# A change to a kernel

A Trainium2 kernel in raw Bass. Each change is traced through the code before it is run; then its result is given, and at the end why.

## The inputs

From the reference program:

~~~python
kernel_name = 'mk_hybrid_d2_jaxref_r8_5c1448'
~~~

The reference program's inputs, by name, type and shape:

~~~text
L0_attn_a_hidden_states: float32 [8, 256, 256]
L0_attn_a_q_a_w: float32 [192, 256]
L0_attn_a_q_a_ln_w: float32 [192]
L0_attn_a_q_b_w: float32 [3072, 192]
L0_attn_a_kv_a_w: float32 [128, 256]
L0_attn_a_kv_a_ln_w: float32 [64]
L0_attn_a_kv_b_w: float32 [4096, 64]
L0_attn_a_o_w: float32 [256, 2048]
L0_attn_b_Wq: float32 [256, 2048]
L0_attn_b_Wk: float32 [256, 2048]
L0_attn_b_Wv: float32 [256, 2048]
L0_attn_b_Wa: float32 [256, 16]
L0_attn_b_ba: float32 [16]
L0_attn_b_Wb: float32 [256, 16]
L0_attn_b_bb: float32 [16]
L0_attn_b_Wg: float32 [256, 2048]
L0_attn_b_Wo: float32 [2048, 256]
L0_attn_b_conv_q_w: float32 [2048, 1, 4]
L0_attn_b_conv_q_b: float32 [2048]
L0_attn_b_conv_k_w: float32 [2048, 1, 4]
L0_attn_b_conv_k_b: float32 [2048]
L0_attn_b_conv_v_w: float32 [2048, 1, 4]
L0_attn_b_conv_v_b: float32 [2048]
L0_attn_b_ln_w: float32 [128]
L0_attn_b_ln_b: float32 [128]
L0_ffn_weight: float32 [256, 256]
L0_ffn_bias: float32 [256]
L1_attn_a_Wq_a: float32 [256, 192]
L1_attn_a_q_norm_w: float32 [192]
L1_attn_a_Wq_b: float32 [192, 3072]
L1_attn_a_Wk_rope: float32 [256, 64]
L1_attn_a_Wkv_a: float32 [256, 64]
L1_attn_a_kv_norm_w: float32 [64]
L1_attn_a_Wkv_b: float32 [64, 4096]
L1_attn_a_Wo: float32 [2048, 256]
L1_attn_b_Wq: float32 [256, 256]
L1_attn_b_bq: float32 [256]
L1_attn_b_Wk: float32 [256, 256]
L1_attn_b_bk: float32 [256]
L1_attn_b_Wv: float32 [256, 256]
L1_attn_b_bv: float32 [256]
L1_attn_b_Wo: float32 [256, 256]
L1_attn_b_bo: float32 [256]
L1_ffn_ln1_w: float32 [256]
L1_ffn_ln2_w: float32 [256]
L1_ffn_Wq: float32 [256, 256]
L1_ffn_Wk: float32 [256, 256]
L1_ffn_Wv: float32 [256, 256]
L1_ffn_Wo: float32 [256, 256]
L1_ffn_A: float32 [256, 16]
L1_ffn_B: float32 [16, 1024]
L1_ffn_W_in_base: float32 [1024, 256]
L1_ffn_W_up_base: float32 [1024, 256]
L1_ffn_W_down: float32 [256, 1024]
~~~

## The kernel

This version passes the check below. Parts that the changes do not touch are left out, as marked.

~~~python
import concourse.bass as bass
from concourse import mybir
from collections import namedtuple
from contextlib import ExitStack
F32 = mybir.dt.float32
BF16 = mybir.dt.bfloat16
ALU = mybir.AluOpType
ACT = mybir.ActivationFunctionType
AX = mybir.AxisListType
P = 128
NB = 8
T = 256
# ... lines 13 to 20 left out
        self.sem = ctx.enter_context(nc.semaphore(name))
# ... lines 22 to 28 left out
class Core:
    def __init__(self, ctx, nc, ins):
# ... lines 31 to 34 left out
        self.ident = sb("ident", [P, P])
# ... lines 36 to 46 left out
        self.banks = ctx.enter_context(nc.psum_tensor("bank", [P, 8, 512], F32))
        self.bank = [self.banks[:, i] for i in range(8)]
# ... lines 49 to 81 left out
        self.core, self.ctx, self.name, self.prefix = core, ctx, name, prefix
# ... lines 83 to 95 left out
def load_inputs(core):
    nc, ins = core.nc, core.ins
    with nc.Block() as block:
        @block.sync
        def _(sp):
            sp.dma_start(core.x[:, 0], ins["x"][0]).then_inc(core.ready, 16)
            sp.dma_start(core.ident[:], ins["ident"][:]).then_inc(core.ready, 16)
            sp.dma_start(core.mask[:], ins["mask"][:]).then_inc(core.ready, 16)
        @block.vector
        def _(dve):
# ... lines 106 to 109 left out
            nc.vector.tensor_copy(core.ident_bf[:], core.ident[:])
# ... lines 111 to 149 left out
def transpose_tokens_pe(core, bank, src, ready, it):
    out = bank[:, :].rearrange("p (c t) -> p c t", c=KC)
    for t in range(NT):
        for c in range(KC):
            last = core.nc.tensor.transpose(out[:, c, t * P:(t + 1) * P], src[:, t, c * P:(c + 1) * P],
                                            core.ident[:])
# ... lines 156 to 158 left out
CL = 64
# ... lines 160 to 194 left out
        sem = lambda name: ctx.enter_context(nc.semaphore(name))
# ... lines 196 to 221 left out
        sem = lambda name: ctx.enter_context(nc.semaphore(name))
# ... lines 223 to 230 left out
Opening = namedtuple("Opening", [
    "overlay_end", "set_up_pool", "set_up_dve", "xnT_pe", "xnT_act", "ab_pe", "ab_raw_act",
    "ab_act", "ab_dve", "gates_sp", "alpha_sp", "project_pe", "evacuate_act", "taps_dve",
    "sigmoid_act", "silu", "decay_dve", "last_dve", "kk_pe", "nT_dve", "n_pe", "n_act"])
def mla_sublayer(core, g, tern, call, following, opening):
# ... lines 236 to 248 left out
    with ExitStack() as ctx:
# ... lines 250 to 360 left out
        def ternary_copy_act(act, b):
# ... lines 362 to 366 left out
            nc.scalar.copy(ternary_xnT(b)[:].rearrange("p c t -> p (c t)"), ternary_bank(b)[:, :])\
# ... lines 368 to 417 left out
        def query_weights_pe(pe, half):
            pe.wait_ge(g.queries_in, queries_in)
            for c in range(2):
                rows = (P, QL1)[c]
                for j in range(8):
                    h = half * 8 + j
                    last = nc.tensor.matmul(core.bank[1 + 2 * half + c][0:rows, j * CL:(j + 1) * CL],
# ... lines 425 to 427 left out
        def query_weights_dve(dve):
            for half in range(2):
                for c, dst in ((0, wq0), (1, wq1)):
                    rows = (P, QL1)[c]
                    dve.wait_ge(g.wq_in_psum, 4 * call + 2 * half + c + 1)
                    nc.vector.tensor_copy(
                        dst[0:rows, half * 8:half * 8 + 8, 0:CL],
                        core.bank[1 + 2 * half + c][0:rows].rearrange("p (h c) -> p h c", h=8))\
# ... lines 436 to 455 left out
        def output_weights_act(act):
            if after_attention:
                act.wait_ge(tern.weight_step, WEIGHT_STEPS)
            for n, bank in enumerate(OUT_BANKS):
                act.wait_ge(g.w_out_in_psum, 4 * call + n + 1)
                nc.scalar.copy(w_out[:, 2 * n:2 * n + 2].rearrange("p a b -> p (a b)"),
# ... lines 462 to 525 left out
        def prep_early_act(act, it):
# ... lines 527 to 529 left out
            nc.scalar.copy(core.xnT[:].rearrange("p c t -> p (c t)"), b_prep[:, :])\
                .then_inc(core.xnT_ready.sem, 1)
        def prep_lat_act(act, it, tiles):
            for t in tiles:
# ... lines 534 to 537 left out
                nc.scalar.copy(lat[:, t], b_prep[:, 0:LAT]).then_inc(g.lat_ready.sem, 1)
# ... lines 539 to 544 left out
        def prep_late_pe(pe, it):
# ... lines 546 to 549 left out
            for t in range(NT):
                nc.tensor.transpose(b_prep[:, t * P:(t + 1) * P], q_tok[:, t, 0:P], core.ident[:])
                last = nc.tensor.transpose(b_prep[:, T + t * P:T + (t + 1) * P], k_tok[:, t],
                                           core.ident[:])
            last.then_inc(g.latT_in_psum.sem, 1)
            for t in range(NT):
                last = nc.tensor.transpose(b_qT1[:, t * P:(t + 1) * P], q_tok[:, t, P:QL],
                                           core.ident[:])
            last.then_inc(g.latT_in_psum.sem, 1)
        def prep_late_act(act, it):
            half = (it + 1) % 2
            act.wait_ge(*g.latT_in_psum(it, 1))
            act.wait_ge(*g.scores_in_psum(it, 0))
            nc.scalar.copy(latT[:, half].rearrange("p a t -> p (a t)"), b_prep[:, :])\
                .then_inc(g.latT_ready.sem, 1)
            act.wait_ge(*g.latT_in_psum(it, 2))
            nc.scalar.copy(qT1[0:QL1, half], b_qT1).then_inc(g.latT_ready.sem, 1)
# ... lines 567 to 584 left out
        def rope_dve(dve, n):
# ... lines 586 to 591 left out
            for lo in (CL, CL + R // 2):
                rows, other = slice(lo, lo + 32), slice(lo ^ 32, (lo ^ 32) + 32)
# ... lines 594 to 604 left out
        def abs_act(act, n):
            act.wait_ge(*g.q_in_psum(0, n + 1))
            act.wait_ge(*g.scores_in_psum(0, 2 * n - 2))
            nc.scalar.copy(q[0:CL, n % 2].rearrange("p j t -> p (j t)"), b_q[0:CL, :])\
                .then_inc(g.q_abs_ready.sem, 1)
        def scores_pe(pe, n, j):
# ... lines 611 to 616 left out
            nc.tensor.matmul(out[:, 0:P], q[:, n % 2, j, 0:P], keys[:, 0:P], start=True, stop=True,
                             skip_group_check=True)
            nc.tensor.matmul(out[:, P:3 * P], q[:, n % 2, j, P:T], keys, start=False, stop=True,
                             skip_group_check=True).then_inc(g.scores_in_psum.sem, 1)
        def max_dve(dve, n, j):
# ... lines 622 to 624 left out
            for t, cols in enumerate((slice(0, P), slice(P, 3 * P))):
                last = masked_max_dve(core, probs[:, h % AHEAD, cols], b_s[j][:, cols], cols,
                                      nmax[:, h % AHEAD, t:t + 1])
            last.then_inc(g.max_ready.sem, 1)
        def exp_act(act, n, j):
# ... lines 630 to 633 left out
            for t, cols in enumerate((slice(0, P), slice(P, 3 * P))):
                own = probs[:, h % AHEAD, cols]
# ... lines 636 to 639 left out
        def transposes_pe(pe, n, j):
            h = 2 * n + j
            pe.wait_ge(*g.probsT_ready(0, h - 1))
            if n < PAIRS_ALL:
                pe.wait_ge(*g.probs_ready(0, h + 1))
                for b in range(3):
                    last = nc.tensor.transpose(b_pT[j][:, b * P:(b + 1) * P],
                                               probs[:, h % AHEAD, b * P:(b + 1) * P],
                                               core.ident[:])
            if n > 0:
                pe.wait_ge(*g.recip_spread(0, n))
                last = nc.tensor.transpose(b_pT[j][:, 3 * P:4 * P], wide_recip[:, (n - 1) % 2, j],
                                           core.ident[:])
            last.then_inc(g.probsT_in_psum.sem, 1)
        def transposed_act(act, n, j):
# ... lines 655 to 658 left out
            nc.scalar.copy(probsT[:, j, lo:hi], b_pT[j][:, lo:hi]).then_inc(g.probsT_ready.sem, 1)
# ... lines 660 to 670 left out
        def pv_pe(pe, n):
# ... lines 672 to 676 left out
            for j in range(2):
                nc.tensor.matmul(b_o[CL * j:CL * (j + 1), 0:T], values[:, it % 2, 0],
                                 probsT[:, j, 0:T], start=True, stop=False,
                                 tile_position=(0, CL * j), skip_group_check=True)
            for j in range(2):
                last = nc.tensor.matmul(b_o[CL * j:CL * (j + 1), P:T], values[:, it % 2, 1],
                                        probsT[:, j, T:3 * P], start=False, stop=True,
                                        tile_position=(0, CL * j), skip_group_check=True)
# ... lines 685 to 693 left out
        def project_out_pe(pe, n):
# ... lines 695 to 698 left out
            for t in range(NT):
                last = nc.tensor.matmul(b_y[:, t * D:(t + 1) * D], oT[:, n % 2, t * P:(t + 1) * P],
                                        w_out[:, p], start=(p == 0 and t == 0),
                                        stop=(p == PAIRS - 1), skip_group_check=True)
# ... lines 703 to 710 left out
        with nc.Block() as block:
# ... lines 712 to 876 left out
            def _(act):
# ... lines 878 to 887 left out
                for n in range(PAIRS_ALL + 1):
# ... lines 889 to 908 left out
                    if last_slot == PAIRS:
                        opening.ab_act(act, 0)
# ... lines 911 to 957 left out
                        ln_rstd_pool(core, pool, DELTA_AT)
                    if n == (NB - 1) * PAIRS + 1 and after_attention:
                        opening.set_up_pool(pool)
                    if ternary_in(it) is not None:
                        if p == 5:
                            ln_rstd_pool(core, pool, ternary_at(ternary_in(it)))
                        if p == 6:
                            ternary_bias_pool(pool, ternary_in(it))
                    spread_pool(pool, n)
                    pool.wait_ge(*g.recip_spread(0, n + 1))
                if after_attention:
                    opening.silu(pool, 0, 2)
                    opening.silu(pool, 0, 3)
                    ln_rstd_pool(core, pool, ternary_at(NB - 1))
                    opening.silu(pool, 0, 4)
                    ternary_bias_pool(pool, NB - 1)
        core.ln_ran(2 * NB + 1 if after_attention else 2 * NB)
        for s in g.prep + g.loop:
            s.ran(NB)
        g.probsT_in_psum.base += 2
        g.probsT_ready.base += 2
GH = 4
GROUPS = H // GH
CHUNKS = GROUPS * NT
# ... lines 982 to 988 stand in the diff
CONV = 6
KSCALE = 128 ** -0.5
MINUS_PLUS, PLUS_PLUS, TWICE = 0, HALF, 3 * HALF
class Delta:
    def __init__(self, ctx, core):
        sem = lambda name: ctx.enter_context(core.nc.semaphore(name))
        self.set_up = sem("d_set_up")
        self.ab_in_psum, self.ab_ready = sem("ab_in_psum"), sem("ab_ready")
        self.ab_raw = sem("ab_raw")
        self.beta_ready = sem("d_beta_ready")
        self.running_ready = sem("d_running_ready")
        self.gates_stored = sem("d_gates_stored")
        self.alpha_in = [sem("d_alpha0_in"), sem("d_alpha1_in")]
        self.running_in = sem("d_running_in")
        self.proj_in_psum, self.proj_out = sem("proj_in_psum"), sem("proj_out")
        self.tap_done, self.sigmoid_ready = sem("tap_done"), sem("sigmoid_ready")
        self.qkv_ready = sem("qkv_ready")
        self.decay_ready, self.last_ready = sem("decay_ready"), sem("d_last_ready")
        self.kk_in_psum, self.nT_ready = sem("kk_in_psum"), sem("nT_ready")
        self.qk_in_psum, self.pT_ready = sem("d_qk_in_psum"), sem("pT_ready")
        self.n_in_psum, self.n_ready = sem("n_in_psum"), sem("n_ready")
        self.v_in_psum, self.v_ready = sem("d_v_in_psum"), sem("d_v_ready")
# ... lines 1011 to 1016 stand in the diff
        self.ks_in_psum, self.rhs_ready = sem("ks_in_psum"), sem("rhs_ready")
        self.o_in_psum, self.o_stats, self.o_mv = sem("do_in_psum"), sem("o_stats"), sem("o_mv")
        self.o_var, self.o_rstd, self.o_normal = sem("o_var"), sem("o_rstd"), sem("o_normal")
        self.oT_in_psum, self.oT_affine = sem("doT_in_psum"), sem("oT_affine")
        self.og_ready, self.out_done = sem("og_ready"), sem("out_done")
def delta_weights(core, ctx):
    w = Weights(core, ctx, "d", "d_")
    HW = H * P
    w.k, w.q, w.v, w.g = (w.load(n, [P, KC, HW]) for n in ("wk", "wq", "wv", "wg"))
    w.o = w.load("wo", [P, H, D])
    w.a, w.b = w.load("wa", [P, KC, H]), w.load("wb", [P, KC, H])
    w.bias_a, w.bias_b = w.load("ba", [H, 1]), w.load("bb", [1, H])
    w.taps = w.load("taps", [P, 3, H, TAPS])
    w.tap_bias = w.load("tap_bias", [P, 3, H])
    w.ln_w, w.ln_b = w.load("o_w", [P, 1]), w.load("o_b", [P, 1])
    return w
def need(eng, sem, count):
    if count > 0:
        eng.wait_ge(sem, count)
def delta_sublayer(core, mla, tern, w):
    nc, ins = core.nc, core.ins
    with ExitStack() as ctx:
        g = Delta(ctx, core)
        w_k, w_q, w_v, w_g, w_o, w_a, w_b = w.k, w.q, w.v, w.g, w.o, w.a, w.b
# ... lines 1041 to 1053 left out
        signs = lay("d_signs", [P, 5 * HALF], BF16)
        alpha = [lay("d_alpha0", [P, GH, P])]
        decay = [lay("d_decay0", [P, GH, P + 1])]
        nT0, n0 = [lay("d_nT0", [P, GH, P])], [lay("d_n0", [P, GH, P])]
# ... lines 1058 to 1060 left out
        b_step, b_join = core.banks[:, 2:4], core.banks[:, 4:6]
# ... lines 1062 to 1072 left out
        def set_up_dve(dve):
            nc.vector.memset(running[:, 0:1], 1.0)
            for r in range(2):
                rows = slice(r * HALF, (r + 1) * HALF)
                for n, factor in enumerate((-1.0, 1.0, 1.0, 2.0, 2.0)):
                    nc.vector.tensor_scalar(signs[rows, n * HALF:(n + 1) * HALF],
                                            core.ident[rows, rows], factor, None, ALU.mult)
# ... lines 1080 to 1084 left out
        def xnT_act(act, b, rounds):
# ... lines 1086 to 1088 left out
            nc.scalar.copy(core.xnT[:].rearrange("p c t -> p (c t)"), b_proj[:, :])\
                .then_inc(core.xnT_ready.sem, 1)
        def ab_pe(pe, b):
# ... lines 1092 to 1095 left out
            need(pe, g.v_ready, b * CHUNKS - 2)
            need(pe, g.pT_ready, b * CHUNKS - 2)
# ... lines 1098 to 1107 left out
        def ab_raw_act(act):
            act.wait_ge(g.ab_in_psum, 1)
            nc.scalar.copy(alphaT[:], b_proj[0:H, 0:T])
            nc.scalar.copy(beta[:, 0].rearrange("p t h -> p (t h)"), b_proj[:, T:T + NT * H])\
                .then_inc(g.ab_raw, 1)
        def ab_act(act, b):
            if b == 0:
                w.wait(act)
                act.wait_ge(g.ab_raw, 1)
            else:
                act.wait_ge(g.ab_in_psum, b + 1)
            need(act, g.gates_stored, 32 * b)
            need(act, g.running_ready, b)
            need(act, g.pT_ready, (b - 1) * CHUNKS)
            need(act, g.last_ready, (b - 1) * GROUPS)
            own = beta[:, b % 2].rearrange("p t h -> p (t h)")
            nc.scalar.activation(alphaT[:], b_qk[0:H, 0:T] if b > 0 else alphaT[:], ACT.Sigmoid,
                                 bias=b_a[:])
            nc.scalar.activation(own, b_qk[:, T:T + NT * H] if b > 0 else own, ACT.Sigmoid)\
                .then_inc(g.ab_ready, 1)
# ... lines 1128 to 1141 left out
        def alpha_sp(sp, u):
            b, grp, c = u // CHUNKS, (u // 2) % GROUPS, u % 2
# ... lines 1144 to 1168 left out
        def evacuate_act(act, q):
# ... lines 1170 to 1186 left out
            nc.scalar.copy(wide(raw[:, r % 2]), b_proj[:, :]).then_inc(g.proj_out, 1)
# ... lines 1188 to 1223 left out
        def where(u):
            G, c = u // 2, u % 2
            return G, (G % GROUPS) * GH, c, G % 2, slice(c * P, (c + 1) * P)
        def decay_dve(dve, u):
# ... lines 1228 to 1232 left out
            for j in range(GH):
                last = nc.vector.tensor_tensor_scan(
                    decay[u % 2][:, j, 1:P + 1], alpha[u % 2][:, j], core.ident[:], 0.0,
                    ALU.mult, ALU.add)
            last.then_inc(g.decay_ready, 1)
        def last_dve(dve, u):
            G, h0, c, buf, tok = where(u)
            dve.wait_ge(g.decay_ready, u + 1)
            dve.wait_ge(g.ab_ready, u // CHUNKS + 1)
            need(dve, g.yw_ready, G - 1)
            nc.vector.tensor_tensor(last_w[:, buf], decay[u % 2][:, :, P],
                                    beta[:, (u // CHUNKS) % 2, 0, h0:h0 + GH], ALU.mult)\
# ... lines 1245 to 1248 left out
            need(pe, g.n_ready, u)
            need(pe, g.k_ready, u // 2)
            for j in range(GH):
                last = nc.tensor.matmul(b_kk[:, j * P:(j + 1) * P], kT[buf][:, j, tok],
                                        kT[buf][:, j, tok], start=True, stop=True)
            last.then_inc(g.kk_in_psum, 1)
        def nT_dve(dve, u):
            G, h0, c, buf, tok = where(u)
            dve.wait_ge(g.kk_in_psum, u + 1)
            dve.wait_ge(g.decay_ready, u + 1)
            dve.wait_ge(g.beta_ready, u // CHUNKS + 1)
            if u == 1:
                dve.wait_ge(g.set_up, 2)
            need(dve, g.step_in_psum, STEPS * (u - 2) + 1)
            for j in range(GH):
                last = nc.vector.scalar_tensor_tensor(
                    out=nT0[u % 2][:, j], in0=b_kk[:, j * P:(j + 1) * P],
                    scalar=nbeta[:, (u // CHUNKS) % 2, c, h0 + j:h0 + j + 1],
                    in1=decay[u % 2][:, j, 0:P], op0=ALU.mult, op1=ALU.mult)
            last.then_inc(g.nT_ready, 1)
        def n_pe(pe, u):
            pe.wait_ge(g.nT_ready, u + 1)
            for j in range(GH):
                last = nc.tensor.transpose(b_kk[:, j * P:(j + 1) * P], nT0[u % 2][:, j],
                                           core.ident[:])
# ... lines 1274 to 1280 stand in the diff
            need(pe, g.n_ready, min(u + 2, UNITS))
            for j in range(GH):
                last = nc.tensor.transpose(b_kk[:, j * P:(j + 1) * P], kT[buf][:, j, tok],
                                           core.ident[:])
            last.then_inc(g.k_in_psum, 1)
        def k_act(act, u):
            G = u // 2
            act.wait_ge(g.k_in_psum, G + 1)
            need(act, g.state_in_psum, G)
            nc.scalar.copy(wide(k_tok[:]), b_kk[:, :]).then_inc(g.k_ready, 1)
        opening = Opening(
            lay.next, set_up_pool, set_up_dve, xnT_pe, xnT_act, ab_pe, ab_raw_act, ab_act, ab_dve,
            gates_sp, alpha_sp, project_pe, evacuate_act, taps_dve, sigmoid_act, silu, decay_dve,
            last_dve, kk_pe, nT_dve, n_pe, n_act)
        mla_sublayer(core, mla, tern, 0, [w], opening)
        def sb(name, shape, dt=F32):
            return ctx.enter_context(nc.sbuf_tensor(f"d_{name}", shape, dt))
        sb("opened", [P, (lay.next - lay.base) // 4])
        acc = sb("acc", [P, 3, 2, T])
        alpha.append(sb("alpha1", [P, GH, P]))
        decay.append(sb("decay1", [P, GH, P + 1]))
        nT0.append(sb("nT1", [P, GH, P]))
        n0.append(sb("n1", [P, GH, P]))
        for halves, name in ((kT, "kT1"), (qT, "qT1"), (vT, "vT1"), (gT, "gT1")):
            halves.append(sb(name, [P, GH, T]))
# ... lines 1306 to 1308 left out
        corner = sb("corner", [P, 2, P])
        tT = sb("tT", [P, 2, GH, P])
# ... lines 1311 to 1315 left out
        def v_pe(pe, u):
# ... lines 1317 to 1319 left out
            if u % CHUNKS == CHUNKS - 2 and u + 2 < UNITS:
                pe.wait_ge(g.ab_ready, u // CHUNKS + 2)
            elif u == 0:
                pe.wait_ge(g.ab_ready, 1)
            for j in range(GH):
                last = nc.tensor.transpose(b_qk[:, j * P:(j + 1) * P], vT[buf][:, j, tok],
                                           core.ident[:])
            last.then_inc(g.v_in_psum, 1)
        def v_act(act, u):
# ... lines 1329 to 1331 left out
            nc.scalar.copy(wide(v_tok[:, u % 2]), b_qk[:, :]).then_inc(g.v_ready, 1)
# ... lines 1333 to 1338 left out
                                        qT[buf][:, j, tok], start=True, stop=True)
            last.then_inc(g.qk_in_psum, 1)
        def pT_dve(dve, u):
            G, h0, c, buf, tok = where(u)
            dve.wait_ge(g.qk_in_psum, u + 1)
            need(dve, g.o_in_psum, u - 1)
            for j in range(GH):
                last = nc.vector.scalar_tensor_tensor(
                    out=pT[:, u % 2, j], in0=b_qk[:, j * P:(j + 1) * P],
                    scalar=beta[:, (u // CHUNKS) % 2, c, h0 + j:h0 + j + 1],
                    in1=decay[u % 2][:, j, 1:P + 1], op0=ALU.mult, op1=ALU.mult)
            last.then_inc(g.pT_ready, 1)
        def kq_pool(pool, G):
            buf, tok = G % 2, slice(P, T)
            pool.wait_ge(g.running_in, 16 * (G + 1))
            pool.wait_ge(g.qkv_ready, G * CONV + 4)
            need(pool, g.ks_in_psum, G)
            need(pool, g.o_in_psum, 2 * G)
            nc.gpsimd.tensor_tensor(kg[:], kT[buf][:, :, tok], g_decay[:, :, 0:P], ALU.mult)\
                .then_inc(g.kq_decayed, 1)
            nc.gpsimd.tensor_tensor(qg[:], qT[buf][:, :, tok], g_decay[:, :, 1:P + 1], ALU.mult)\
                .then_inc(g.kq_decayed, 1)
        TILES = [(s, r) for r in range(2) for s in range(2)]
        half = lambda i: slice(i * HALF, (i + 1) * HALF)
# ... lines 1363 to 1369 stand in the diff
                            tile_position=(r * HALF, s * HALF), skip_group_check=True)
            def constant(lo, source, start):
                for s, r in TILES:
                    nc.tensor.matmul(lhsT=core.ident_bf[half(r), half(r)],
                                     rhs=signs[half(r), source:source + P], start=start, stop=False,
                                     **tile(s, r, lo, P))
            if l == 0:
                for pair in range(2):
                    constant(pair * P, MINUS_PLUS, pair == 0)
                constant(lo_a, PLUS_PLUS, False)
            elif l < LEVELS - 1:
                constant(lo_a, TWICE, True)
            for pair in range(2):
                lo_v, lo_t, lo_u = pair * P, pair * P + HALF, lo_a + pair * HALF
                def operands(s, r):
                    if l == 0:
                        j = 2 * pair + s
                        return (n0[u % 2][half(r), j, half(r)], nT0[u % 2][half(r), j, half(r)],
                                core.ident[half(r), half(r)])
                    return (power[half(r), s, lo_u:lo_u + HALF], power[half(r), s, lo_v:lo_t],
                            power[half(r), s, lo_t:lo_t + HALF])
                for s, r in TILES:
                    uT, v, t = operands(s, r)
                    if 0 < l < LEVELS - 2:
                        nc.tensor.matmul(lhsT=uT, rhs=power[half(r), s, lo_v:lo_v + P], start=False,
                                         stop=True, **tile(s, r, lo_v, P))
                    elif l == 0:
                        nc.tensor.matmul(lhsT=uT, rhs=v, start=False, stop=True,
                                         **tile(s, r, lo_v, HALF))
                    elif l == LEVELS - 2:
                        nc.tensor.matmul(lhsT=uT, rhs=t, start=False, stop=True,
                                         **tile(s, r, lo_t, HALF))
                    else:
                        last = nc.tensor.matmul(lhsT=uT, rhs=t, start=(pair == 0), stop=True,
                                                **tile(s, r, pair * P + s * HALF, HALF))
                if l == 0:
                    for s, r in TILES:
                        uT, v, t = operands(s, r)
                        nc.tensor.matmul(lhsT=uT, rhs=t, start=False, stop=True,
                                         **tile(s, r, lo_t, HALF))
                if l < LEVELS - 1:
                    for s, r in TILES:
                        uT, v, t = operands(s, r)
                        last = nc.tensor.matmul(lhsT=v, rhs=uT, start=False, stop=True,
                                                **tile(s, r, lo_u, HALF))
            last.then_inc(g.step_in_psum, 1)
        def step_act(act, u, l):
            act.wait_ge(g.step_in_psum, STEPS * u + l + 1)
            if l < LEVELS - 1:
                nc.scalar.copy(power[:], b_step[:, :, 0:3 * P]).then_inc(g.step_out, 1)
                return
            need(act, g.y_in_psum, u - 1)
            for i in range(2):
                heads = tT[half(i), u % 2, :, half(i)].rearrange("p (q s) t -> p s q t", s=2)
                last = nc.scalar.copy(
                    heads, b_step[half(i), :, 0:2 * P].rearrange("p s (q t) -> p s q t", q=2)
                    [:, :, :, half(i)])
# ... lines 1427 to 1465 stand in the diff
                pe.wait_ge(g.rhs_ready, e // 2 + 1)
            need(pe, g.y_ready, e)
            if e == 0:
                pe.wait_ge(g.set_up, 3)
            for j in range(GH):
                last = nc.tensor.matmul(b_y[:, j * P:(j + 1) * P], tT[:, e % 2, j],
                                        v_tok[:, 0, j] if c == 0 else rhs[:, j],
                                        start=True, stop=True)
            last.then_inc(g.y_in_psum, 1)
        def y_act(act, e):
            act.wait_ge(g.y_in_psum, e + 1)
            need(act, g.o_in_psum, e)
            need(act, g.yw_ready, (e + 1) // 2)
            nc.scalar.copy(wide(y[:]), b_y[:, :]).then_inc(g.y_ready, 1)
        def yw_dve(dve, e):
            G = e // 2
            dve.wait_ge(g.y_ready, e + 1)
            dve.wait_ge(g.last_ready, G + 1)
            need(dve, g.state_in_psum, G)
            for j in range(GH):
                last = nc.vector.tensor_scalar(yw[:, j], y[:, j], last_w[:, G % 2, j:j + 1], None,
                                               ALU.mult)
            last.then_inc(g.yw_ready, 1)
        def state_pe(pe, e):
# ... lines 1490 to 1496 left out
        def state_act(act, e):
# ... lines 1498 to 1501 left out
            nc.scalar.copy(wide(state[:]), b_y[:, :]).then_inc(g.state_ready, 1)
# ... lines 1503 to 1557 left out
        def oT_pe(pe, e):
            pe.wait_ge(g.o_normal, e + 1)
            for j in range(GH):
                last = nc.tensor.transpose(b_o[:, j * P:(j + 1) * P], o_n[:, j], core.ident[:])
# ... lines 1562 to 1574 left out
        def out_pe(pe, e):
            G, h0, c, buf, tok = where(e)
            first, final = e % CHUNKS < 2, e % CHUNKS >= CHUNKS - 2
            pe.wait_ge(g.og_ready, e + 1)
            if e % CHUNKS == 0:
                pe.wait_ge(*core.x_updated(e // CHUNKS, 0))
            for j in range(GH):
                last = nc.tensor.matmul(b_out[:, c * D:(c + 1) * D], og[:, j], w_o[:, h0 + j],
                                        start=(e % CHUNKS == 0 and j == 0),
                                        stop=(final and j == GH - 1), skip_group_check=True)
            last.then_inc(g.out_done, 1)
        def residual_dve(dve, b):
            dve.wait_ge(g.out_done, CHUNKS * (b + 1))
            xb = core.x[:, b].rearrange("p t d -> p (t d)")
            nc.vector.tensor_tensor(xb, xb, b_out[:, :], ALU.add).then_inc(core.x_updated.sem, 1)
        def rounds_of(u):
            q = (u // 2 + 1) * RPG + (u % 2) * 4
            return q if q < ALL_GROUPS * RPG else None
        with nc.Block() as block:
            @block.sync
            def _(sp):
                for u in range(UNITS - 1):
                    alpha_sp(sp, u + 1)
                    if u % CHUNKS == CHUNKS - 2 and u + 2 < UNITS:
                        gates_sp(sp, u // CHUNKS + 1)
            @block.tensor
            def _(pe):
# ... lines 1602 to 1617 stand in the diff
                        step_pe(pe, u, 2)
                    if e >= 0:
                        o_pe(pe, e)
                        if e % 2 == 0:
                            state_pe(pe, e)
                    if live:
                        step_pe(pe, u, 3)
                    if q is not None:
                        project_pe(pe, q + 1)
                    if u + 1 < UNITS:
                        n_pe(pe, u + 1)
                    if live:
                        v_pe(pe, u)
                        step_pe(pe, u, 4)
                    if q is not None:
                        project_pe(pe, q + 2)
                    if live and u % 2 == 0:
                        k_pe(pe, u)
                    if e >= 0 and e % 2 == 0:
                        ks_pe(pe, e)
                    if live:
                        step_pe(pe, u, 5)
                    if e >= 0:
# ... lines 1641 to 1655 stand in the diff
                for u in range(UNITS + 1):
                    e, n, G = u - 1, u % CHUNKS, u // 2
                    ahead = G + 1 if G + 1 < ALL_GROUPS and u < UNITS else None
                    if u + 1 < UNITS:
                        decay_dve(dve, u + 1)
                        if u % 2 == 1:
                            last_dve(dve, u + 1)
                    if u % 2 == 1 and ahead is not None:
                        taps_dve(dve, ahead, 3)
                    if e >= 0 and e % 2 == 0:
                        yw_dve(dve, e)
                    if n == 1 and u > 1:
                        residual_dve(dve, u // CHUNKS - 1)
                    if u + 1 < UNITS:
                        nT_dve(dve, u + 1)
                    if u % 2 == 0 and ahead is not None:
                        taps_dve(dve, ahead, 0)
                    if n == CHUNKS - 2 and u + 2 < UNITS:
                        ab_dve(dve, u // CHUNKS + 1)
                    if e >= 0:
                        o_stats_dve(dve, e)
                    if e >= 0 and u % 2 == 0:
                        o_normal_dve(dve, e)
                    if ahead is not None:
                        taps_dve(dve, ahead, 1 if u % 2 == 0 else 4)
                    if e >= 0 and u % 2 == 1:
                        o_normal_dve(dve, e)
                    if u % 2 == 0 and ahead is not None:
                        silu(dve, ahead, 0)
                    if e >= 0 and e % 2 == 0:
                        rhs_dve(dve, e)
                    if ahead is not None:
                        taps_dve(dve, ahead, 2 if u % 2 == 0 else 5)
                    if u < UNITS:
                        pT_dve(dve, u)
                    if u % 2 == 0 and ahead is not None:
                        silu(dve, ahead, 1)
                    if n == 3 and u + 5 < UNITS:
                        ln_stats_dve(core, dve, ln_at(u // CHUNKS + 1), u // CHUNKS + 1)
                    if n == 4 and u + 4 < UNITS:
                        ln_normalize_dve(core, dve, ln_at(u // CHUNKS + 1), u // CHUNKS + 1)
                residual_dve(dve, NB - 1)
            @block.scalar
            def _(act):
                for u in range(UNITS + 1):
# ... lines 1701 to 1718 stand in the diff
                        step_act(act, u, 2)
                    if e >= 0 and e % 2 == 0:
                        state_act(act, e)
                    if live:
                        step_act(act, u, 3)
                    if q is not None:
                        evacuate_act(act, q + 1)
                    if u + 1 < UNITS:
                        n_act(act, u + 1)
                    if live:
                        v_act(act, u)
                        step_act(act, u, 4)
                    if ahead is not None:
                        sigmoid_act(act, ahead, 3 if odd else 0)
                    if q is not None:
                        evacuate_act(act, q + 2)
                    if live:
                        step_act(act, u, 5)
                    if e >= 0:
# ... lines 1738 to 1753 stand in the diff
                pool.wait_ge(g.set_up, 2)
                nc.gpsimd.memset(tT[half(1), :, :, half(0)], 0.0).then_inc(g.set_up, 1)
                pool.wait_ge(g.set_up, 3)
                for u in range(UNITS + 1):
                    e, n, G = u - 1, u % CHUNKS, u // 2
                    ahead = G + 1 if G + 1 < ALL_GROUPS and u < UNITS else None
                    if u % 2 == 0 and u < UNITS:
                        silu(pool, G, 5)
                    if u % 2 == 1 and ahead is not None:
                        silu(pool, ahead, 2)
                    if e >= 0:
                        o_rstd_pool(pool, e)
                    if u % 2 == 0 and u < UNITS:
                        kq_pool(pool, G)
                    if u % 2 == 1 and ahead is not None:
                        silu(pool, ahead, 3)
                    if e >= 0:
                        og_pool(pool, e)
                    if u % 2 == 1 and ahead is not None:
                        silu(pool, ahead, 4)
                    if n == 3 and u + 5 < UNITS:
                        ln_rstd_pool(core, pool, ln_at(u // CHUNKS + 1))
        core.ln_ran(NB - 1)
HD = D // H
GS = 4
# ... lines 1779 to 1819 left out
        sem = lambda name: ctx.enter_context(core.nc.semaphore(name))
# ... lines 1821 to 1861 left out
def small_stream(core, wf, wr, out):
    nc = core.nc
    with ExitStack() as ctx:
# ... lines 1865 to 1884 left out
        heads, b_side, b_step, b_y = (core.banks[:, 0:GS], core.bank[7],
# ... lines 1886 to 1981 left out
        def xnT_act(act, j):
# ... lines 1983 to 1987 left out
            nc.scalar.copy(xT[:, j % TOKENS_DEEP].rearrange("p c t -> p (c t)"), b_side[:, :])\
# ... lines 1989 to 1998 left out
        def v_evacuate(eng, j):
# ... lines 2000 to 2002 left out
            if is_ffn(j):
                last = nc.scalar.copy(v[:, j % 2, :, :, 0:HD], values)
# ... lines 2005 to 2024 left out
        def qk_act(act, j, r_):
            need(act, g.qk_in_psum, ROUNDS * j + r_ + 1)
            own_rows_act(act, j, r_, b_side[:, 0:T])
            nc.scalar.copy(qk[:, j % 2, r_, 1], b_side[:, T:2 * T]).then_inc(g.qk_ready, 1)
# ... lines 2029 to 2119 left out
        def scores_pe(pe, s):
# ... lines 2121 to 2124 left out
            for cols, tok, keys in ((slice(0, P), slice(0, P), P),
                                    (slice(P, 3 * P), slice(P, T), T)):
                for i in range(GS):
                    rows = slice(32 * i, 32 * (i + 1))
                    last = nc.tensor.matmul(heads[:, i, cols], qm[rows, j % 2, k // 2, k % 2, tok],
                                            qk[rows, j % 2, k // 2, 1, 0:keys],
                                            start=(cols.start == 0), stop=True, tile_position=(32 * i, 0),
                                            skip_group_check=True)
            last.then_inc(g.scores_in_psum, 1)
        def max_dve(dve, s, members_):
            need(dve, g.scores_in_psum, s + 1)
            need(dve, g.probsT_in_psum, GS * (s - 1))
            for i in members_:
                for t, cols in ((0, slice(0, P)), (1, slice(P, 3 * P))):
                    masked_max_dve(core, probs[:, s % 2, i, cols], heads[:, i, cols], cols,
                                   nmax[:, s % 2, t, i:i + 1]).then_inc(g.max_ready, 1)
        def exp_act(act, s):
            for i in range(GS):
                for t, cols in ((0, slice(0, P)), (1, slice(P, 3 * P))):
                    need(act, g.max_ready, 2 * (GS * s + i) + t + 1)
                    own = probs[:, s % 2, i, cols]
# ... lines 2146 to 2148 left out
        def transposes_pe(pe, s):
            for i in range(GS):
                need(pe, g.probs_ready, GS * s + i + 1)
                for n in range(3):
                    last = nc.tensor.transpose(heads[:, i, n * P:(n + 1) * P],
                                               probs[:, s % 2, i, n * P:(n + 1) * P], core.ident[:])
                last.then_inc(g.probsT_in_psum, 1)
        def copy_act(act, s):
            need(act, g.pv_in_psum, s)
            for i in (0, 2):
                need(act, g.probsT_in_psum, GS * s + i + 1)
                nc.scalar.copy(probsT[:, i], heads[:, i, 0:SCORE_COLS]).then_inc(g.copied_act, 1)
# ... lines 2161 to 2166 left out
        def pv_pe(pe, s):
# ... lines 2168 to 2173 left out
            for i, h in enumerate(members(k)):
                nc.tensor.matmul(b_side[32 * i:32 * (i + 1), 0:T], v[:, j % 2, 0, h],
                                 probsT[:, i, 0:T], start=True, stop=False,
                                 tile_position=(0, 32 * i), skip_group_check=True)
            for i, h in enumerate(members(k)):
                last = nc.tensor.matmul(b_side[32 * i:32 * (i + 1), P:T], v[:, j % 2, 1, h],
                                        probsT[:, i, T:3 * P], start=False, stop=True,
                                        tile_position=(0, 32 * i), skip_group_check=True)
# ... lines 2182 to 2186 left out
        def oT_dve(dve, s):
            j, k = s // SETS, s % SETS
            cols = slice(HD * (k % 2), HD * (k % 2 + 1))
# ... lines 2190 to 2194 left out
            nc.vector.tensor_tensor(blocks(scaled[:])[:, :, cols], blocks(turned[:])[:, :, 0:HD],
# ... lines 2196 to 2204 left out
        def out_pe(pe, j):
            need(pe, g.oT_ready, 2 * (j + 1))
            need(pe, g.residual_done, j)
            for c in range(KC):
                for t in range(NT):
                    last = nc.tensor.matmul(b_y[:, t * D:(t + 1) * D],
                                            oT[:, j % OT_DEEP, c, t * P:(t + 1) * P], wr.o[:, c],
                                            start=(c == 0 and t == 0), stop=(c == KC - 1),
                                            skip_group_check=True)
# ... lines 2214 to 2233 left out
        def gate_up_pe(pe, j, step):
            f = HIDDEN_STEPS * RANK[j] + step
            need(pe, g.act_ready, f - 1)
            for n, w in enumerate((wf.w_up, wf.w_in)):
                for c in range(KC):
                    nc.tensor.matmul(b_step[f % 2][:, n * T:(n + 1) * T],
                                     w[:, c, step * P:(step + 1) * P], xT[:, j % TOKENS_DEEP, c],
                                     start=(c == 0 and n == 0), stop=(n == 0 and c == KC - 1),
                                     skip_group_check=True)
        def modulate_pe(pe, j, step):
            f = HIDDEN_STEPS * RANK[j] + step
            need(pe, g.modh_ready, RANK[j] + 1)
            nc.tensor.matmul(b_step[f % 2][:, T:2 * T], wf.b[:, step * P:(step + 1) * P],
                             modh[:, RANK[j] % MOD_DEEP], start=False, stop=True,
                             skip_group_check=True).then_inc(g.gate_up_in_psum, 1)
        def gate_act(act, j, step):
# ... lines 2250 to 2252 left out
            nc.scalar.activation(gate_t[:, f % 2], b_step[f % 2][:, T:2 * T], ACT.Tanh, scale=0.5)\
                .then_inc(g.gate_tanh, 1)
        def hidden_dve(dve, j, step):
# ... lines 2256 to 2258 left out
            nc.vector.scalar_tensor_tensor(out=silu[:, f % 2], in0=gate_t[:, f % 2], scalar=1.0,
                                           in1=b_step[f % 2][:, T:2 * T], op0=ALU.add,
# ... lines 2261 to 2265 left out
            nc.vector.tensor_tensor(hidden[:, f % STEPS_DEEP], silu[:, f % 2], b_step[f % 2][:, 0:T],
                                    ALU.mult).then_inc(g.act_ready, 1)
        def down_pe(pe, j, step):
# ... lines 2269 to 2272 left out
            for t in range(NT):
                last = nc.tensor.matmul(b_y[:, t * D:(t + 1) * D],
                                        hidden[:, f % STEPS_DEEP, t * P:(t + 1) * P], wf.down[:, step],
                                        start=(step == 0 and t == 0), stop=(step == HIDDEN_STEPS - 1),
                                        skip_group_check=True)
# ... lines 2278 to 2295 left out
        def y_pe(pe, s):
            for j, step in steps_at(s):
                down_pe(pe, j, step)
            for j in out_at(s):
                out_pe(pe, j)
# ... lines 2301 to 2303 left out
        with nc.Block() as block:
            @block.tensor
            def _(pe):
                for s in range(FIRST, ALL_SLOTS):
# ... lines 2308 to 2317 left out
                    if not steps_at(s):
                        y_pe(pe, s - 1)
# ... lines 2320 to 2330 left out
                    if steps_at(s):
                        y_pe(pe, s - 1)
# ... lines 2333 to 2412 left out
        core = Core(ctx, nc, ins)
# ... lines 2414 to 2425 left out
def layout(i):
# ... lines 2427 to 2434 left out
    f["ident"] = np.eye(P, dtype=np.float32)
# ... lines 2436 to 2519 left out
~~~

## The check

Each version is built for the chip and then run in the instruction-level simulator with its race detector on. The run must end, and the outputs must be finite and agree with the reference within bounds. A version can fail by a data race, a semaphore race, a deadlock, NaN or inf, wrong values, a read of memory that it has not written, or a refusal by the build. The simulator fills memory that was never written with NaN and refuses most reads of bytes that still belong to an earlier tile. The race detector takes semaphore waits and drains, with what follows from them, as order. Queue order serves between TensorE's matmuls and transposes, except in the row-tile case below; on another engine it does not order a compute instruction's write after an earlier compute instruction's read, whatever the distance. It also counts as data races, when nothing orders them, two engines on one PSUM bank and 32-partition quadrant, reads included; two matmuls from different row tiles of one tiling mode into one bank and quadrant; and two Pool instructions in which different Q7 cores both read or both write the same 16 partitions, the cores being counted from each operand's start partition. A wait on an engine's compute instruction covers its earlier compute instructions. Most reads of SBUF or PSUM bytes last written under another tensor's name are refused, padding included.

## Change 1, to the kernel above

~~~diff
--- before.py
+++ after.py
@@ -982,7 +982,7 @@
 UNITS = NB * CHUNKS
 ALL_GROUPS = NB * GROUPS
 LEVELS = 6
-STEPS = LEVELS + 2
+STEPS = LEVELS
 HALF = P // 2
 TAPS = 4
 RPG = 8
@@ -1011,6 +1011,7 @@
         self.k_in_psum, self.k_ready = sem("d_k_in_psum"), sem("d_k_ready")
         self.kq_decayed = sem("kq_decayed")
         self.step_in_psum, self.step_out = sem("d_step_in_psum"), sem("d_step_out")
+        self.close_in_psum, self.close_out = sem("d_close_in_psum"), sem("d_close_out")
         self.y_in_psum, self.y_ready = sem("dy_in_psum"), sem("dy_ready")
         self.yw_ready = sem("yw_ready")
         self.state_in_psum, self.state_ready = sem("state_in_psum"), sem("state_ready")
@@ -1274,7 +1275,7 @@
             last.then_inc(g.n_in_psum, 1)
         def n_act(act, u):
             act.wait_ge(g.n_in_psum, u + 1)
-            need(act, g.step_in_psum, STEPS * (u - 2) + LEVELS + 1)
+            need(act, g.close_in_psum, 2 * (u - 2) + 1)
             nc.scalar.copy(wide(n0[u % 2][:]), b_kk[:, :]).then_inc(g.n_ready, 1)
         def k_pe(pe, u):
             G, h0, c, buf, tok = where(u)
@@ -1363,7 +1364,7 @@
         def step_pe(pe, u, l):
             if l == 0:
                 pe.wait_ge(g.n_ready, u + 1)
-            need(pe, g.step_out, STEPS * u + l if l > 0 else STEPS * u - 1)
+            need(pe, g.step_out, STEPS * u + l)
             lo_a = 2 * P
             def tile(s, r, lo, width):
                 return dict(out=b_step[half(s), r, lo:lo + width],
@@ -1427,39 +1428,39 @@
             last.then_inc(g.step_out, 1)
         def corner_pe(pe, u):
             pe.wait_ge(g.step_out, STEPS * u + LEVELS)
-            for j in range(GH):
-                pair, c = j // 2, j % 2
-                cols = slice(3 * P + pair * HALF, 3 * P + (pair + 1) * HALF)
-                nc.tensor.matmul(b_step[half(c), 0, cols], tT[half(0), u % 2, j, half(0)],
-                                 core.ident[half(0), half(0)], start=True, stop=True,
-                                 tile_position=(0, c * HALF), skip_group_check=True)
-                last = nc.tensor.matmul(b_step[half(c), 1, cols], n0[u % 2][half(1), j, half(0)],
-                                        tT[half(1), u % 2, j, half(1)], start=True, stop=True,
-                                        tile_position=(HALF, c * HALF), skip_group_check=True)
-            last.then_inc(g.step_in_psum, 1)
-        def corner_act(act, u):
-            act.wait_ge(g.step_in_psum, STEPS * u + LEVELS + 1)
-            nc.scalar.copy(corner[:], b_step[:, :, 3 * P:4 * P]).then_inc(g.step_out, 1)
-        def join_pe(pe, u):
-            pe.wait_ge(g.step_out, STEPS * u + LEVELS + 1)
             need(pe, g.y_ready, u)
             need(pe, g.oT_affine, u)
             need(pe, g.rhs_ready, (u + 1) // 2 if u % 2 == 1 else 0)
             for j in range(GH):
                 pair, c = j // 2, j % 2
                 cols = half(pair)
+                nc.tensor.matmul(b_join[half(c), 0, cols], tT[half(0), u % 2, j, half(0)],
+                                 core.ident[half(0), half(0)], start=True, stop=True,
+                                 tile_position=(0, c * HALF), skip_group_check=True)
+                last = nc.tensor.matmul(b_join[half(c), 1, cols], n0[u % 2][half(1), j, half(0)],
+                                        tT[half(1), u % 2, j, half(1)], start=True, stop=True,
+                                        tile_position=(HALF, c * HALF), skip_group_check=True)
+            last.then_inc(g.close_in_psum, 1)
+        def corner_act(act, u):
+            act.wait_ge(g.close_in_psum, 2 * u + 1)
+            nc.scalar.copy(corner[:], b_join[:, :, 0:P]).then_inc(g.close_out, 1)
+        def join_pe(pe, u):
+            pe.wait_ge(g.close_out, 2 * u + 1)
+            for j in range(GH):
+                pair, c = j // 2, j % 2
+                cols = half(pair)
                 last = nc.tensor.matmul(b_join[half(0), c, cols], corner[half(c), 0, cols],
                                         corner[half(c), 1, cols], start=True, stop=True,
                                         tile_position=(c * HALF, 0), skip_group_check=True)
-            last.then_inc(g.step_in_psum, 1)
+            last.then_inc(g.close_in_psum, 1)
         def join_act(act, u):
-            act.wait_ge(g.step_in_psum, STEPS * (u + 1))
+            act.wait_ge(g.close_in_psum, 2 * (u + 1))
             heads = tT[half(0), u % 2, :, half(1)].rearrange("p (q s) t -> p s q t", s=2)
             nc.scalar.copy(heads, b_join[half(0), :, 0:P].rearrange("p s (q t) -> p s q t", q=2))\
-                .then_inc(g.step_out, 1)
+                .then_inc(g.close_out, 1)
         def y_pe(pe, e):
             c = e % 2
-            pe.wait_ge(g.step_out, STEPS * (e + 1))
+            pe.wait_ge(g.close_out, 2 * (e + 1))
             if c == 0:
                 pe.wait_ge(g.v_ready, e + 1)
             else:
@@ -1602,16 +1603,20 @@
                 for u in range(UNITS + 1):
                     e, n, q = u - 1, u % CHUNKS, rounds_of(u)
                     live = u < UNITS
+                    if e >= 0:
+                        corner_pe(pe, e)
                     if live:
                         step_pe(pe, u, 0)
-                    if e >= 0:
-                        y_pe(pe, e)
                     if u + 1 < UNITS:
                         kk_pe(pe, u + 1)
                     if n == CHUNKS - 2 and u + 2 < UNITS:
                         ab_pe(pe, u // CHUNKS + 1)
+                    if e >= 0:
+                        join_pe(pe, e)
                     if live:
                         step_pe(pe, u, 1)
+                    if e >= 0:
+                        y_pe(pe, e)
                     if q is not None:
                         project_pe(pe, q)
                     if live:
@@ -1641,15 +1646,12 @@
                         oT_pe(pe, e)
                     if live:
                         qk_pe(pe, u)
-                        corner_pe(pe, u)
                     if q is not None:
                         project_pe(pe, q + 3)
                     if e >= 0:
                         out_pe(pe, e)
                     if n == CHUNKS - 3 and u + 3 < UNITS:
                         xnT_pe(pe, u // CHUNKS + 1, q + 4)
-                    if live:
-                        join_pe(pe, u)
             @block.vector
             def _(dve):
                 taps_dve(dve, 0, CONV - 1)
@@ -1701,18 +1703,22 @@
                     e, n, G, q = u - 1, u % CHUNKS, u // 2, rounds_of(u)
                     live, odd = u < UNITS, u % 2
                     ahead = G + 1 if G + 1 < ALL_GROUPS and live else None
+                    if e >= 0:
+                        corner_act(act, e)
                     if live:
                         step_act(act, u, 0)
+                    if n == CHUNKS - 2 and u + 2 < UNITS:
+                        ab_act(act, u // CHUNKS + 1)
+                    if e >= 0:
+                        join_act(act, e)
+                    if live:
+                        step_act(act, u, 1)
                     if e >= 0:
                         y_act(act, e)
                     if odd and ahead is not None:
                         sigmoid_act(act, ahead, 2)
                     if not odd and u < UNITS:
                         sigmoid_act(act, G, 5)
-                    if n == CHUNKS - 2 and u + 2 < UNITS:
-                        ab_act(act, u // CHUNKS + 1)
-                    if live:
-                        step_act(act, u, 1)
                     if q is not None:
                         evacuate_act(act, q)
                     if live:
@@ -1738,16 +1744,12 @@
                         oT_act(act, e)
                     if ahead is not None:
                         sigmoid_act(act, ahead, 4 if odd else 1)
-                    if live:
-                        corner_act(act, u)
-                        if not odd:
-                            k_act(act, u)
+                    if live and not odd:
+                        k_act(act, u)
                     if q is not None:
                         evacuate_act(act, q + 3)
                     if n == CHUNKS - 3 and u + 3 < UNITS:
                         xnT_act(act, u // CHUNKS + 1, q + 4)
-                    if live:
-                        join_act(act, u)
             @block.gpsimd
             def _(pool):
                 nc.gpsimd.memset(decay[1][:, :, 0:1], 0.0).then_inc(g.set_up, 1)
~~~

### Trace

**Step 1. Hunks.**
- `STEPS` goes from `LEVELS + 2` = 8 to 6, which rescales `step_in_psum` and `step_out`.
- Two new semaphores are added: `close_in_psum` and `close_out`.
- `n_act` now waits on `close_in_psum`, guarding `n0`.
- `step_pe` level 0 waits for `STEPS * u` where it waited for `STEPS * u - 1`.
- The corner output moves from `b_step[..., 3P:4P]` (banks 2, 3) to `b_join[..., 0:P]` (banks 4, 5). The three bank guards move from `join_pe` to `corner_pe`. `join_act` and `y_pe` count on the new pair.
- PE, slot u: `corner_pe(e)`, step 0, kk, ab, `join_pe(e)`, step 1, `y_pe(e)`. The corner and join of the previous tail are gone.
- ACT, slot u: `corner_act(e)`, step 0, `ab_act`, `join_act(e)`, step 1, `y_act(e)`. `k_act` keeps its place.

**Step 2. Step counts.** `step_pe` increments `step_in_psum` once per level and `step_act` increments `step_out` once per level, so there are six each per unit.
- u=0: level l waits for `step_out` l, and ACT waits for `step_in_psum` l+1.
- u=1: level 0 waits for 6, the sixth output of unit 0. ACT waits for 7.
- A middle u=13: level 0 waits for 78, after 13 units of six.
- u=UNITS has no steps.

Each count has one source engine, in order. `nT_dve(u)` waits for 6(u-2)+1, which is level 0 of u-2. Only level 0 reads `nT0` (`operands` under `if l == 0`), apart from the earlier `n_pe`. The counts agree.

**Step 3. Close counts.** Corner(e) brings `close_in_psum` to 2e+1 and join(e) to 2e+2. ACT does the same for `close_out`.
- e=0: `corner_act` waits for 1, `join_pe` for `close_out` 1, `join_act` for 2, `y_pe` for `close_out` 2.
- e=13: 27, 27, 28, 28.
- The last e, UNITS-1, runs in slot UNITS under `e >= 0`, outside `live`, on both engines.

No increment is missing or ambiguous.

**Step 4. Is `n0` overwritten too early?** `n_act(v)` refills `n0[v % 2]`, last read by `corner_pe(v-2)`. It needs 2(v-2)+1, exactly that corner. For v=0 and 1 the count is negative and `need` skips it. For v=2, in slot 1, it waits for 1, and `corner_pe(0)` is first on PE in slot 1. That is neither early nor circular.

**Step 5. Are banks 4 and 5 free at the corner?** Other users of these banks appear through the guards: y, o/oT and ks results. The line defining their views is left out. `corner_pe(e)` waits for `y_ready` e, `oT_affine` e and, for odd e, `rhs_ready` (e+1)/2.
- e=1: y_act(0), the affine of unit 0 and rhs for e=0 must be finished.
- The state result goes into `b_y` and is read by `state_act`. Whether `ks_pe` waits for `state_ready` is in left-out lines. `corner_pe` carries the same guards as the old join, and the same producers are in the preceding slot.
- e=2: `y_pe(1)` already waited for `rhs_ready` 1 on this queue, so the even case needs none.
- The previous reader `join_act(e-1)` is covered because `y_pe(e-1)` waited for `close_out` 2e.

The move takes the guards to the first writer, so the new corner write has every order the old join write had.

**Step 6. Bank use between corner and y.** `corner_act` reads banks 4 and 5 while PE runs step 0 (banks 2, 3), kk (`b_kk`) and ab (`b_qk`, as `ab_act` reads it). `join_pe` waits for `close_out` 2e+1 before it writes. `join_act` reads rows 0–63, and step 1 stays in banks 2 and 3. `y_pe` waits for 2(e+1). The o and state matmuls come later on PE, and the DVE readers of `b_o` come after them. No two engines share a bank and quadrant there.

**Step 7. Row tiles.** Corner writes index 0 (bank 4) from row tile 0 and index 1 (bank 5) from row tile 64. Join has `tile_position=(c * HALF, 0)` and bank index c: row tile 0 into bank 4, row tile 64 into bank 5. Even without the wait, no bank gets two row tiles. Operand start partitions match: `tT[half(0)]` with the identity's `half(0)`, and `n0[half(1)]` with `tT[half(1)]`. The outputs start at partition 64c with column tile 64c.

**Step 8. Flags and coverage.** Each corner matmul has `start=True`. Pair 1 clears pair 0's bits in that bank and quadrant. The Trainium skill's PSUM page says bits are cleared and not data, and no product here accumulates. The four j values cover both halves, both indices and columns 0:128, so `b_join[:, :, 0:P]` is wholly written before `corner_act` reads it. Join then overwrites rows 0–63, with c and pair matching the old layout in `corner`.

**Step 9. SBUF reuse.** `corner` is rewritten by `corner_act(e)`, which waits for `corner_pe(e)`, queued after `join_pe(e-1)`, its reader. `tT[u % 2]` is rewritten by `step_act(u, 5)` after `y_in_psum` reaches u-1, so y(u-2) and the earlier corner and join are done. `y_pe` needs both the diagonal and the corner of `tT`: `close_out` 2(e+1) comes from `join_act(e)`, later on ACT than `step_act(e, 5)`. The zero block is held by `set_up` 3. `power` in `step_act(u, 0)` follows the level-5 reads, since level 0 is queued behind them.

**Step 10. Does the new order deadlock?** In slot 6 with CHUNKS 8 (inferred from `n == 3 and u + 5`), ACT waits corner(5), step 0, ab(1), join(5), step 1, y(5), and PE supplies them in that order. `ab_pe` needs `v_ready` 6 and `pT_ready` 6, both from slot 5. `ab_act` wants `last_ready` 0, `pT_ready` 0, `running_ready` 1 and `gates_stored` 32, older work. `corner_pe` waits only for slot-e products, which the old join also needed at the end of slot e. `y_act(e)` waits for `o_in_psum` e and `yw_ready` (e+1)//2, older than DVE's `yw_dve(e)` wherever that would circle. The delayed sigmoids keep their order with the evacuations. No cycle appears.

**Step 11. Does the earlier `ab_act` overwrite live data?** It writes `beta[:, b % 2]` and `alphaT`. `pT_ready` (b-1)·CHUNKS and `last_ready` (b-1)·GROUPS cover batch b-2's readers, and `gates_stored` and `running_ready` guard the gate data. Neither relies on `y_act`. `b_qk` is reused by `v_pe` only after `ab_ready`.

**Step 12. Weighing.** The riskiest new access is the corner write into banks 4 and 5. It is closed by `need(pe, g.y_ready, u)`, `need(pe, g.oT_affine, u)` and the `rhs_ready` line, now ahead of it. Two more semaphores are a small cost, though the total cannot be formed. Left-out waits remain a slight risk. The forecast is a pass.

Verdict before the run: it passes the check (chance of passing: 90 in 100).

### Result

The version passed the check. It also gave the right result on a Trainium2 chip.

## Why change 1 passed

A near version failed with a data race:

~~~text
PsumBankConflict: PSUM bank conflict (core 0): Activation READ(bank) and the earlier PE WRITE(bank) both use PSUM bank 2, partitions 0-31, and nothing orders them: the earlier instruction is PE instruction #1874 and engine Activation is only synchronized with PE instructions through #1853.
Prior Instruction I-7594 :  PE Matmult out=[dt.float32@bank_set+1280:[[4096, 64], [1, 64]]] in=[dt.float32@d_n1_set:[[512, 64], [1, 64]], dt.float32@d_nT1_set:[[512, 64], [1, 64]]] start_tensor_calc=False stop_tensor_calc=True tile_size=(64, 64) tile_position=(0, 0) 
[cut]
~~~

From that version to this one:

~~~diff
--- before.py
+++ after.py
@@ -1429,11 +1429,14 @@
         def corner_pe(pe, u):
             pe.wait_ge(g.step_out, STEPS * u + LEVELS)
+            need(pe, g.y_ready, u)
+            need(pe, g.oT_affine, u)
+            need(pe, g.rhs_ready, (u + 1) // 2 if u % 2 == 1 else 0)
             for j in range(GH):
                 pair, c = j // 2, j % 2
-                cols = slice(3 * P + pair * HALF, 3 * P + (pair + 1) * HALF)
-                nc.tensor.matmul(b_step[half(c), 0, cols], tT[half(0), u % 2, j, half(0)],
+                cols = half(pair)
+                nc.tensor.matmul(b_join[half(c), 0, cols], tT[half(0), u % 2, j, half(0)],
                                  core.ident[half(0), half(0)], start=True, stop=True,
                                  tile_position=(0, c * HALF), skip_group_check=True)
-                last = nc.tensor.matmul(b_step[half(c), 1, cols], n0[u % 2][half(1), j, half(0)],
+                last = nc.tensor.matmul(b_join[half(c), 1, cols], n0[u % 2][half(1), j, half(0)],
                                         tT[half(1), u % 2, j, half(1)], start=True, stop=True,
                                         tile_position=(HALF, c * HALF), skip_group_check=True)
@@ -1441,10 +1444,7 @@
         def corner_act(act, u):
             act.wait_ge(g.close_in_psum, 2 * u + 1)
-            nc.scalar.copy(corner[:], b_step[:, :, 3 * P:4 * P]).then_inc(g.close_out, 1)
+            nc.scalar.copy(corner[:], b_join[:, :, 0:P]).then_inc(g.close_out, 1)
         def join_pe(pe, u):
             pe.wait_ge(g.close_out, 2 * u + 1)
-            need(pe, g.y_ready, u)
-            need(pe, g.oT_affine, u)
-            need(pe, g.rhs_ready, (u + 1) // 2 if u % 2 == 1 else 0)
             for j in range(GH):
                 pair, c = j // 2, j % 2
~~~

The riskiest point is the corner product of the previous unit. It now sits at the head of the next slot, where PE goes straight on to `step_pe(pe, u, 0)` in banks 2 and 3 while ACT runs `corner_act`. This version puts the corner in `b_join[half(c), 0, cols]` (banks 4, 5), and ACT reads `b_join[:, :, 0:P]`. `join_pe`, the next printed writer there, first waits for `close_out` 2u+1. The guards on `y_ready`, `oT_affine` and `rhs_ready` moved with the first write.

In the near version the corner stayed in `b_step[:, :, 3 * P:4 * P]`. The message names an Activation read and an earlier PE write in bank 2, partitions 0-31. The write reads `d_n1_set` and `d_nT1_set`, which is a level-0 step product. The reader, likely `corner_act`, waits only for the corner, and ACT is synchronized with PE through #1853, before #1874. The columns differ, but the rule works by bank and quadrant. That rule stands in the check and in the Trainium skill's PSUM page.

In the starting kernel, `join_pe` waited for the corner's `step_out` before the next `step_pe` level 0, so the bank was quiet.

The trace in hindsight. The forecast was right. Step 6 decided it: the corner read in banks 4 and 5 runs beside step 0 in banks 2 and 3, and join waits for `close_out` 2e+1. Steps 2, 3 and 4 recount correctly. Step 5 left the bank views and `ks_pe`'s waits to left-out lines; step 10 inferred CHUNKS = 8 from a loop condition and took part of its no-cycle claim from slot order; step 11 relied on unprinted gate code. The simulator pass settles those doubts for the checker, and the correct result on the chip shows that this run neither hung nor gave wrong values.

To carry over. When a product is moved beside another stage's matmuls, check that its evacuation and those matmuls use different PSUM bank and quadrant pairs, or that a wait separates them, and move the bank's reuse guards to the new first write.
